# Softmax division moved per head into the attention phase on GpSimd, with an unrolled, four-deep output phase that reads finished attention rows

A Trainium2 kernel in raw Bass, reviewed for correctness before it was run.

## The reference

~~~python
import numpy as np
import jax
import jax.numpy as jnp
def _softmax(x, axis=-1):
    return jax.nn.softmax(x, axis=axis)
def _gelu(x):
    return jax.nn.gelu(x, approximate=True)
def _silu(x):
    return jax.nn.silu(x)
def _sigmoid(x):
    return jax.nn.sigmoid(x)
def _layernorm(x, axis=-1, eps=1e-05):
    m = jnp.mean(x, axis=axis, keepdims=True)
    v = jnp.var(x, axis=axis, keepdims=True)
    return (x - m) / jnp.sqrt(v + eps)
def _scatter_add(tgt, idx, src, axis=0):
    return tgt.at[idx].add(src)
def _segment_sum(src, seg, n):
    return jax.ops.segment_sum(src, seg, n)
kernel_name = 'mk_prb_d1_jaxref_r4_5b9f2b'
def setup_inputs(seed: int=0):
    np.random.seed(seed)
    _w = jnp.asarray
    def _L0_attn_setup():
        import jax, jax.numpy as jnp
        import numpy as np
        HIDDEN = 256
        HEADS = 16
        HEAD_DIM = HIDDEN // HEADS
        SCALE = HEAD_DIM ** (-0.5)
        key = jax.random.key(seed)
        ks = jax.random.split(key, 9)
        init = 1.0 / np.sqrt(HIDDEN)
        hidden_states = jax.random.normal(ks[0], (8, 256, HIDDEN), dtype=jnp.float32)
        def lin(k):
            kw, kb = jax.random.split(k)
            W = jax.random.uniform(kw, (HIDDEN, HIDDEN), jnp.float32, -init, init)
            b = jax.random.uniform(kb, (HIDDEN,), jnp.float32, -init, init)
            return (W, b)
        Wq, bq = lin(ks[1])
        Wk, bk = lin(ks[2])
        Wv, bv = lin(ks[3])
        Wo, bo = lin(ks[4])
        return {'hidden_states': hidden_states, 'Wq': Wq, 'bq': bq, 'Wk': Wk, 'bk': bk, 'Wv': Wv, 'bv': bv, 'Wo': Wo, 'bo': bo}
    _L0_attn_in = _L0_attn_setup()
    def _L0_ffn_setup():
        import jax, jax.numpy as jnp
        import numpy as np
        import math
        GOLDEN_CENTER = 1.0 / math.e
        GOLDEN_LOWER = 0.5 - math.log(4.0 / 3.0)
        GOLDEN_UPPER = 0.5
        B, T, D = (4, 512, 256)
        E = 8
        I = 1024 // (E // 2)
        def _routing_weights(x, Wr, temperature):
            inh = jax.nn.sigmoid(x @ Wr / temperature)
            in_zone = (inh >= GOLDEN_LOWER) & (inh <= GOLDEN_UPPER)
            dist = jnp.abs(inh - GOLDEN_CENTER)
            w = jnp.exp(-dist / 0.1) * in_zone.astype(x.dtype)
            wsum = w.sum(axis=-1, keepdims=True)
            no_expert = wsum < 1e-08
            fb = jnp.exp(-dist / 0.3)
            _, top2 = jax.lax.top_k(fb, 2)
            fb_mask = jax.nn.one_hot(top2, E, dtype=x.dtype).sum(axis=-2)
            fb_w = fb * fb_mask
            fb_w = fb_w / jnp.clip(fb_w.sum(axis=-1, keepdims=True), 1e-08)
            w = jnp.where(no_expert, fb_w, w)
            wsum = w.sum(axis=-1, keepdims=True)
            return w / jnp.clip(wsum, 1e-08)
        key = jax.random.key(seed)
        k = jax.random.split(key, 6)
        s_d = 1.0 / math.sqrt(D)
        s_i = 1.0 / math.sqrt(I)
        return {'x': jax.random.normal(k[0], (B, T, D), jnp.float32), 'Wg': jax.random.normal(k[1], (E, D, I), jnp.float32) * s_d, 'Wu': jax.random.normal(k[2], (E, D, I), jnp.float32) * s_d, 'Wd': jax.random.normal(k[3], (E, I, D), jnp.float32) * s_i, 'Wr': jax.random.normal(k[4], (D, E), jnp.float32) * s_d, 'temperature': jnp.ones((1,), jnp.float32)}
    _L0_ffn_in = _L0_ffn_setup()
    _d = {'L0_attn_hidden_states': _L0_attn_in['hidden_states'], 'L0_attn_Wq': _L0_attn_in['Wq'], 'L0_attn_bq': _L0_attn_in['bq'], 'L0_attn_Wk': _L0_attn_in['Wk'], 'L0_attn_bk': _L0_attn_in['bk'], 'L0_attn_Wv': _L0_attn_in['Wv'], 'L0_attn_bv': _L0_attn_in['bv'], 'L0_attn_Wo': _L0_attn_in['Wo'], 'L0_attn_bo': _L0_attn_in['bo'], 'L0_ffn_Wg': _L0_ffn_in['Wg'], 'L0_ffn_Wu': _L0_ffn_in['Wu'], 'L0_ffn_Wd': _L0_ffn_in['Wd'], 'L0_ffn_Wr': _L0_ffn_in['Wr'], 'L0_ffn_temperature': _L0_ffn_in['temperature']}
    _x0 = _d['L0_attn_hidden_states']
    _d['L0_attn_hidden_states'] = jax.random.normal(jax.random.fold_in(jax.random.key(seed), 1), (2, 4096, 256), dtype=_x0.dtype)
    del _x0
    return _d
def reference(L0_attn_hidden_states, L0_attn_Wq, L0_attn_bq, L0_attn_Wk, L0_attn_bk, L0_attn_Wv, L0_attn_bv, L0_attn_Wo, L0_attn_bo, L0_ffn_Wg, L0_ffn_Wu, L0_ffn_Wd, L0_ffn_Wr, L0_ffn_temperature):
    def _L0_attn_ref(hidden_states, Wq, bq, Wk, bk, Wv, bv, Wo, bo):
        import jax, jax.numpy as jnp
        import numpy as np
        HIDDEN = 256
        HEADS = 16
        HEAD_DIM = HIDDEN // HEADS
        SCALE = HEAD_DIM ** (-0.5)
        b, s, d = hidden_states.shape
        q = (hidden_states @ Wq.T + bq).reshape(b, s, HEADS, HEAD_DIM)
        k = (hidden_states @ Wk.T + bk).reshape(b, s, HEADS, HEAD_DIM)
        v = (hidden_states @ Wv.T + bv).reshape(b, s, HEADS, HEAD_DIM)
        q = q * SCALE
        scores = jnp.einsum('bqhd,bkhd->bhqk', q, k)
        probs = jax.nn.softmax(scores.astype(jnp.float32), axis=-1).astype(scores.dtype)
        out = jnp.einsum('bhqk,bkhd->bqhd', probs, v).reshape(b, s, d)
        return out @ Wo.T + bo
    def _L0_ffn_ref(x, Wg, Wu, Wd, Wr, temperature):
        import jax, jax.numpy as jnp
        import numpy as np
        import math
        GOLDEN_CENTER = 1.0 / math.e
        GOLDEN_LOWER = 0.5 - math.log(4.0 / 3.0)
        GOLDEN_UPPER = 0.5
        B, T, D = (4, 512, 256)
        E = 8
        I = 1024 // (E // 2)
        def _routing_weights(x, Wr, temperature):
            inh = jax.nn.sigmoid(x @ Wr / temperature)
            in_zone = (inh >= GOLDEN_LOWER) & (inh <= GOLDEN_UPPER)
            dist = jnp.abs(inh - GOLDEN_CENTER)
            w = jnp.exp(-dist / 0.1) * in_zone.astype(x.dtype)
            wsum = w.sum(axis=-1, keepdims=True)
            no_expert = wsum < 1e-08
            fb = jnp.exp(-dist / 0.3)
            _, top2 = jax.lax.top_k(fb, 2)
            fb_mask = jax.nn.one_hot(top2, E, dtype=x.dtype).sum(axis=-2)
            fb_w = fb * fb_mask
            fb_w = fb_w / jnp.clip(fb_w.sum(axis=-1, keepdims=True), 1e-08)
            w = jnp.where(no_expert, fb_w, w)
            wsum = w.sum(axis=-1, keepdims=True)
            return w / jnp.clip(wsum, 1e-08)
        weights = _routing_weights(x, Wr, temperature)
        gate = jnp.einsum('btd,edi->beti', x, Wg)
        up = jnp.einsum('btd,edi->beti', x, Wu)
        h = jax.nn.silu(gate) * up
        e_out = jnp.einsum('beti,eid->betd', h, Wd)
        out = jnp.einsum('bte,betd->btd', weights, e_out)
        return out
    x = L0_attn_hidden_states
    xn = _layernorm(x, axis=-1)
    x = x + _L0_attn_ref(xn, L0_attn_Wq, L0_attn_bq, L0_attn_Wk, L0_attn_bk, L0_attn_Wv, L0_attn_bv, L0_attn_Wo, L0_attn_bo) + _L0_ffn_ref(xn, L0_ffn_Wg, L0_ffn_Wu, L0_ffn_Wd, L0_ffn_Wr, L0_ffn_temperature)
    return x
_drawn_inputs = setup_inputs
def setup_inputs(seed=0):
    import zlib
    import numpy as np
    out = dict(_drawn_inputs(seed))
    spreads = {}
    factors = {'L0_attn_Wq': 8.0,
     'L0_attn_bq': 8.0,
     'L0_attn_Wk': 8.0,
     'L0_attn_bk': 64.0,
     'L0_attn_Wv': 6.714,
     'L0_attn_bv': 2.761,
     'L0_attn_bo': 3.59}
    for name, (base, spread) in spreads.items():
        noise = np.random.default_rng([zlib.crc32(name.encode()), seed]).standard_normal(out[name].shape)
        drawn = base * np.exp(spread * noise) if base else spread * noise
        out[name] = jnp.asarray(drawn.astype(out[name].dtype))
    for name, factor in factors.items():
        out[name] = (out[name] * factor).astype(out[name].dtype)
    return out
~~~

## The kernel before

This version passed the check below.

Parts that the change does not touch are left out, as marked.

~~~python
import concourse.bass as bass
from concourse import mybir
from contextlib import ExitStack
F32 = mybir.dt.float32
BF16 = mybir.dt.bfloat16
F32R = mybir.dt.float32r
ALU = mybir.AluOpType
ACT = mybir.ActivationFunctionType
AX = mybir.AxisListType
P = 128
B, S, D = 2, 4096, 256
H, HD = 16, 16
E, FI = 8, 256
TOK = B * S
KC = D // P
GT = 512
NG = TOK // GT
GPB = S // GT
TPG = GT // P
NT = TOK // P
HEADS = B * H
KB = S // P
QH = S // 2
QSUB = QH // GT
QT = QH // P
MAXW = 1024
MAXU = S // MAXW
UNITS = QT * MAXU
AHEAD = 16
SUPERS = 2 * B * H
TERMS = 3 * HD
ROWSM = TERMS + 2
VC = 32
PRING = 16
STB = 3
SLOTS = KB * QSUB + 1
ROWS_AT = 26
SCALE = HD ** -0.5
EPS = 1e-5
CENTER, LOWER, UPPER = 0.36787944117144233, 0.5 - 0.28768207245178085, 0.5
TINY = 1e-8
DMA = 16
def tools(nc, ctx):
    def sb(name, shape, dt):
        return ctx.enter_context(nc.sbuf_tensor(name, shape, dt))
    def pb(name, shape, dt):
        return ctx.enter_context(nc.psum_tensor(name, shape, dt))
    def sem(name):
        return ctx.enter_context(nc.semaphore(name))
    return sb, pb, sem
def wait_alone(engine, sem, value, passed):
    engine.wait_ge(sem, value)
    engine.sem_inc(passed, 1)
def product(nc, out, lhs, rhs, low_low=False):
    terms = [(a, b) for k in range(len(lhs)) for a, b in ((0, 0), (0, 1), (1, 0)) + (((1, 1),) if low_low else ())]
    terms = [(k, a, b) for k in range(len(lhs)) for a, b in terms[:len(terms) // len(lhs)]]
# ... lines 57 to 59 left out
def setup_phase(nc, a, c):
    with ExitStack() as ctx:
# ... lines 62 to 79 left out
        def _(sp):
            for n, name in enumerate(("Wq", "Wk", "Wv", "Wo")):
                sp.dma_start(wnat[:, n, :, :], a[name].rearrange("(c p) i -> p c i", p=P)).then_inc(s_w, DMA)
            sp.dma_start(bq[:, :], a["bq"].rearrange("(c p) -> p c", p=P), allow_slow_non_contiguous=True).then_inc(s_small, DMA)
            sp.dma_start(c.bk[:, :], a["bk"].rearrange("(c p) -> p c", p=P), allow_slow_non_contiguous=True).then_inc(s_small, DMA)
            sp.dma_start(c.bv[:, :], a["bv"].partition_broadcast(P)).then_inc(s_small, DMA)
            sp.dma_start(c.bo[:, :], a["bo"].partition_broadcast(P)).then_inc(s_small, DMA)
# ... lines 87 to 90 left out
        @block.gpsimd
        def _(pool):
            nc.gpsimd.memset(c.ident[:, :], 0.0).then_inc(s_zero, 1)
            nc.gpsimd.memset(c.before[:, :, :], 1.0).then_inc(s_zero, 1)
            pool.wait_ge(s_zero, 2)
            nc.gpsimd.affine_select(out=c.ident[:, :], in_=c.ident[:, :], compare_op=ALU.not_equal, fill=1.0,
                                    base=0, pattern=[[-1, P]], channel_multiplier=1).then_inc(s_id, 1)
            nc.gpsimd.affine_select(out=c.before[:, :, :], in_=c.before[:, :, :], compare_op=ALU.is_gt, fill=0.0,
                                    base=0, pattern=[[1, E], [-1, E]], channel_multiplier=0).then_inc(s_id, 1)
            pool.wait_ge(s_ehigh, 3 * 2)
            nc.gpsimd.tensor_tensor(c.experts[1][:, 2, E - 2:, :, :], raw[2][:, E - 2:, :, :], c.experts[0][:, 2, E - 2:, :, :], ALU.subtract).then_inc(s_id, 1)
        @block.tensor
        def _(pe):
            pe.wait_ge(s_id, 1)
            pe.wait_ge(s_w, 4 * DMA)
            for n in range(4):
                for i in range(KC):
                    u = KC * n + i
                    if u >= 2:
                        pe.wait_ge(s_low, u - 1)
                    for o in range(KC):
                        last = nc.tensor.transpose(psT[u % 2][:, o * P:(o + 1) * P], wnat[:, n, o, i * P:(i + 1) * P], c.ident[:, :])
                    last.then_inc(s_t, 1)
        @block.scalar
        def _(act):
            for u in range(4 * KC):
                act.wait_ge(s_t, u + 1)
                nc.scalar.activation(c.wT[u // KC][0][:, u % KC, :], psT[u % 2][:, 0:D], ACT.Identity,
                                     scale=SCALE if u < KC else 1.0).then_inc(s_high, 1)
            for n in range(3):
                act.wait_ge(s_raw[n], DMA)
                for e0 in (0, E // 2):
                    nc.scalar.activation(c.experts[0][:, n, e0:e0 + E // 2, :, :], raw[n][:, e0:e0 + E // 2, :, :], ACT.Identity).then_inc(s_ehigh, 1)
        @block.vector
        def _(dve):
            for n in range(4):
                for i in range(KC):
                    u = KC * n + i
                    dve.wait_ge(s_high, u + 1)
                    nc.vector.scalar_tensor_tensor(out=c.wT[n][1][:, i, :], in0=psT[u % 2][:, 0:D], scalar=SCALE if n == 0 else 1.0,
                                                   in1=c.wT[n][0][:, i, :].bitcast(F32), op0=ALU.mult, op1=ALU.subtract).then_inc(s_low, 1)
            dve.wait_ge(s_id, 1)
            nc.vector.memset(c.eps[:, :], EPS).then_inc(s_const, 1)
            dve.wait_ge(s_small, 6 * DMA)
            nc.vector.tensor_scalar(c.bqs[:, :], bq[:, :], SCALE, None, ALU.mult).then_inc(s_const, 1)
            nc.vector.reciprocal(c.rtemp[:, :], temp[:, :]).then_inc(s_const, 1)
            nc.vector.tensor_copy(c.wr[0][:, :, :], wr[:, :, :]).then_inc(s_const, 1)
            dve.wait_ge(s_const, 4)
# ... lines 139 to 145 left out
MISC = (("x", 0), ("x", 1), ("route", 0), ("q", 0), ("q", 1), ("k", 0), ("k", 1), ("v", 0), ("v", 1))
MISC_AFTER = {1: (0, 1), 2: (2,), 3: (3, 4), 5: (5, 6), 7: (7, 8)}
SPLITS = 2 * KC
LINKS = 25
def token_phase(nc, a, c):
    with ExitStack() as ctx:
# ... lines 152 to 344 left out
        def _(pool):
            def base_start(g, par):
                pool.wait_ge(x_loaded[par], (g // 2 + 1) * DMA)
                pool.wait_ge(base_stored[par], (g // 2 + 1) * DMA)
                for t in range(TPG):
                    ins = nc.gpsimd.tensor_tensor(base[par][:, t, :], x_in[par][:, t, :], c.bo[:, :], ALU.add)
                ins.then_inc(base_init, 1)
            def before():
                pool.sem_inc(hl_ready, 2)
                base_start(0, 0)
            def body(g, par, last, more):
                for e in range(E):
                    for half in range(KC):
                        pool.wait_ge(hh_ready, (g * E + e) * KC + half + 1)
                        nc.gpsimd.tensor_tensor(hid[e % 2][1][:, half, :], hraw[half][:, :], hid[e % 2][0][:, half, :],
                                                ALU.subtract).then_inc(hl_ready, 1)
# ... lines 361 to 364 left out
        def _(dve):
            def step(instruction, s, value):
                instruction.then_inc(s, 1)
                dve.wait_ge(s, value)
            def norm(g, par, first):
                dve.wait_ge(x_loaded[par], (g // 2 + 1) * DMA)
                for t in range(TPG):
                    ins = nc.vector.bn_stats(stats[:, t, :], x_in[par][:, t, :])
                ins.then_inc(vchain, 1)
                wait_alone(dve, vchain, g * LINKS + 1, passed)
                for t in range(TPG):
                    ins = nc.vector.bn_aggr(mv[:, t, :], stats[:, t, :])
                ins.then_inc(stats_done, 1)
                dve.wait_ge(std_done, g + 1)
                step(nc.vector.reciprocal(rstd[:, :], std[:, :]), vchain, g * LINKS + 2)
                if not first:
                    dve.wait_ge(misc_free, (g - 1) * len(MISC) + KC)
                for t in range(TPG):
                    ins = nc.vector.tensor_scalar(xn[:, t, :], x_in[par][:, t, :], mv[:, t, 0:1], rstd[:, t:t + 1],
                                                  ALU.subtract, ALU.mult)
                ins.then_inc(xn_done, 1)
            def route(g, par, n):
                count = [2]
# ... lines 388 to 396 left out
                nc.vector.tensor_scalar(z, bank[:, 0:TPG * E].rearrange("p (t e) -> p t e", e=E), c.rtemp[:, 0:1], None,
                                        ALU.mult).then_inc(misc_free, 1)
                dve.wait_ge(exp_given, g * 3 + 1)
                link(nc.vector.tensor_scalar(den, ez, 1.0, None, ALU.add))
                link(nc.vector.reciprocal(inh, den))
                link(nc.vector.tensor_scalar(off, inh, CENTER, None, ALU.subtract))
                nc.vector.scalar_tensor_tensor(out=dist, in0=off, scalar=-1.0, in1=off, op0=ALU.mult, op1=ALU.max).then_inc(dist_ready, 1)
                link(nc.vector.tensor_scalar(zone, inh, UPPER, None, ALU.is_le))
                link(nc.vector.scalar_tensor_tensor(out=zone, in0=inh, scalar=LOWER, in1=zone, op0=ALU.is_ge, op1=ALU.mult))
# ... lines 406 to 432 left out
            def misc_unit(g, par, n):
# ... lines 434 to 443 left out
                elif kind in ("q", "k"):
# ... lines 445 to 447 left out
                    nc.vector.scalar_tensor_tensor(out=part[u % 2][:, 1, :], in0=misc[(par * len(MISC) + n) % 2][:, :], scalar=bias[:, i:i + 1],
                                                   in1=part[u % 2][:, 0, :].bitcast(F32), op0=ALU.add, op1=ALU.subtract).then_inc(misc_free, 1)
                elif kind == "v":
                    dve.wait_ge(misc_full, g * len(MISC) + n + 1)
                    bank = misc[(par * len(MISC) + n) % 2]
                    dve.wait_ge(v_stored[i], (g + 1) * DMA)
                    nc.vector.tensor_tensor(v_sb[i][:, :, :], bank[:, :].rearrange("p (t d) -> p t d", d=D),
                                            c.bv[:, :].unsqueeze(1).broadcast_to([P, 2, D]), ALU.add).then_inc(misc_free, 1)
            def add_expert(g, par, e):
                idx = g * E + e
# ... lines 458 to 460 left out
                for hf in range(2):
                    dve.wait_ge(down_full, idx * 2 + hf + 1)
                    for j in range(2):
                        t = 2 * hf + j
                        ins = nc.vector.scalar_tensor_tensor(out=base[par][:, t, :], in0=down[hf][:, j, :], scalar=wts[par][:, t, e:e + 1],
                                                             in1=base[par][:, t, :], op0=ALU.mult, op1=ALU.add)
                    ins.then_inc(down_used, 1)
            def before():
                dve.sem_inc(hid_ready, 2)
# ... lines 470 to 473 left out
            def body(g, par, last, more):
                for e in range(E):
                    for half in range(KC):
                        dve.wait_ge(silu_done, (g * E + e) * KC + half + 1)
                        dve.wait_ge(hl_ready, (g * E + e) * KC + half + 1)
                        nc.vector.tensor_tensor(hraw[half][:, :], gated[half][:, :], up[half][:, :], ALU.mult).then_inc(hid_ready, 1)
                    if e:
                        add_expert(g, par, e - 1)
                    if not last:
                        if e == 0:
                            norm(g + 1, 1 - par, False)
                        for n in MISC_AFTER.get(e, ()):
                            misc_unit(g + 1, 1 - par, n)
                add_expert(g, par, E - 1)
            rolled(dve, before, body)
def attention_phase(nc, a, c):
    with ExitStack() as ctx:
        sb, pb, sem = tools(nc, ctx)
        RING = 2
        kr = [sb(f"kr{i}", [P, S], F32R) for i in range(RING)]
        qr = [sb(f"qr{i}", [P, S], F32R) for i in range(RING)]
        pr = sb("pr", [P, PRING, GT], F32)
        vst = [sb(f"vst{i}", [P, KB, VC], F32) for i in range(RING)]
        oT = sb("oT", [P, GT], F32)
        mx = [sb(f"mx{i}", [P, QT, MAXU], F32) for i in range(2)]
        nm = sb("nm", [P, QT], F32)
        nmp = sb("nmp", [P, 2, QT], F32R)
        mrow = sb("mrow", [2 * QT, P], F32R)
        sc = [pb(f"sc{i}", [P, MAXW], F32) for i in range(2)]
        st = [pb(f"st{i}", [P, GT], F32) for i in range(STB)]
        pv = pb("pv", [P, GT], F32)
        qk_loaded = sem("qk_loaded")
        v_loaded = sem("v_loaded")
        ones_set = sem("ones_set")
        v_cols = sem("v_columns_set")
        sc_full = sem("sc_full")
        sc_read = sem("sc_read")
        max_chain = sem("max_chain")
        st_full = sem("st_full")
        st_read = sem("st_read")
        rows_in = sem("rows_in")
        pv_done = sem("pv_done")
        sums_ready = sem("sums_ready")
        sums_stored = sem("sums_stored")
        passed = sem("passed_a")
        QK_LOADS = 2 * 3 * 2
        ROW_MOVES = 4
        SUM_STORES = 2 * QSUB
        PER = 2 * RING
        LAST = HEADS // RING - 1
        READ_PRE, PV_PRE, SC_PRE = STB, PRING // QSUB, 2
        block = ctx.enter_context(nc.Block())
        def rolled(engine, body):
            body(0, True, False)
            with engine.Fori(1, LAST) as i:
                body(i, False, False)
            body(LAST, False, True)
        def slot_of(kb, j, final=False):
            return QSUB * kb + j + (kb > ROWS_AT and not final)
        ROWS_SLOT = QSUB * (ROWS_AT + 1)
        @block.sync
        def _(sp):
            def load(n, par):
                for w, dst, order in ((0, qr, (0, 1, 0)), (1, kr, (0, 0, 1))):
                    for grp in range(2):
                        for term, hl in enumerate(order):
                            r0 = 64 * grp + HD * term
                            sp.dma_start(dst[par][r0:r0 + HD, :].bitcast(F32), c.parts_d[w, hl, bass.ds(n * HD, HD), :]).then_inc(qk_loaded, DMA)
            def load_v(n, par):
                sp.dma_start(vst[par][:, :, 0:HD],
                             c.v_d[bass.ds((n // H) * S, S), bass.ds((n % H) * HD, HD)].rearrange("(t p) d -> p t d", p=P)).then_inc(v_loaded, DMA)
            def rows(par, hf):
                for grp in range(2):
                    for hl in range(2):
                        r = 64 * grp + TERMS + hl
                        sp.dma_start(qr[par][r:r + 1, hf * QH:(hf + 1) * QH].bitcast(F32).rearrange("r (t q) -> r t q", q=P),
                                     mrow[hl * QT:(hl + 1) * QT, :].bitcast(F32)).then_inc(rows_in, DMA)
            def sums(s, n, hf):
                wait_alone(sp, sums_ready, s + 2, passed)
                for j in range(QSUB):
                    cols = slice(hf * QH + j * GT, hf * QH + (j + 1) * GT)
                    sp.dma_start(c.sums_d[bass.ds(n * HD, HD), cols], oT[VC * j:VC * j + HD, :]).then_inc(sums_stored, DMA)
                    sp.dma_start(c.den_d[bass.ds(n, 1), cols], oT[VC * j + HD:VC * j + HD + 1, :]).then_inc(sums_stored, DMA)
            sp.sem_inc(sums_stored, DMA)
            sp.wait_ge(ones_set, 2)
            load(0, 0)
            sp.wait_ge(v_cols, 4)
            load_v(0, 0)
            wait_alone(sp, st_read, READ_PRE + 1, passed)
            rows(0, 0)
            def body(i, first, last):
                for q in range(PER):
                    s, n, par, hf = PER * i + q, RING * i + q // 2, q // 2, q % 2
                    ending = last and q // 2 == RING - 1
                    if hf == 0 and not ending:
                        wait_alone(sp, st_full, s * SLOTS + 1, passed)
                        load(n + 1, 1 - par)
                        wait_alone(sp, pv_done, s * KB + PV_PRE, passed)
                        load_v(n + 1, 1 - par)
                    if not (ending and hf):
                        wait_alone(sp, st_read, s * SLOTS + ROWS_SLOT + 2 + READ_PRE, passed)
                        rows(par if hf == 0 else 1 - par, 1 - hf)
                    sums(s, n, hf)
            rolled(sp, body)
            sp.wait_ge(sums_stored, (SUPERS * SUM_STORES + 1) * DMA)
        @block.gpsimd
        def _(pool):
            for t in kr:
                nc.gpsimd.memset(t[:, :].bitcast(F32), 1.0).then_inc(ones_set, 1)
            for t in vst:
                nc.gpsimd.memset(t[:, :, HD:HD + 1], 1.0).then_inc(v_cols, 1)
                nc.gpsimd.memset(t[:, :, HD + 1:VC], 0.0).then_inc(v_cols, 1)
        @block.tensor
        def _(pe):
            def max_unit(g, u, par, hf):
                t, k = divmod(u, MAXU)
                q0 = hf * QH + t * P
                pe.wait_ge(sc_read, g - 1 + SC_PRE)
                for grp in range(2):
                    r0, k0 = 64 * grp, k * MAXW + grp * GT
                    last = nc.tensor.matmul(sc[u % 2][:, grp * GT:(grp + 1) * GT], qr[par][r0:r0 + TERMS, q0:q0 + P],
                                            kr[par][r0:r0 + TERMS, k0:k0 + GT], start=True, stop=True)
                last.then_inc(sc_full, 1)
            def score_pair(s, kb, j0, par, hf, final):
                x = slot_of(kb, j0, final)
                pe.wait_ge(st_read, s * SLOTS + x + 1 - STB + 2 + READ_PRE)
                for grp in range(2):
                    r0, q0 = 64 * grp, hf * QH + (j0 + grp) * GT
                    nc.tensor.matmul(st[(x + grp) % STB][:, :], kr[par][r0:r0 + ROWSM, kb * P:(kb + 1) * P],
                                     qr[par][r0:r0 + ROWSM, q0:q0 + GT], start=True, stop=True).then_inc(st_full, 1)
            def turned():
                nc.tensor.transpose(st[ROWS_SLOT % STB][0:2 * QT, 0:P], nmp[:, :, :].rearrange("p h t -> p (h t)").bitcast(F32),
                                    c.ident[:, :]).then_inc(st_full, 1)
            def times_v(s, kb, par, final):
                pe.wait_ge(st_read, s * SLOTS + slot_of(kb, QSUB - 1, final) + 2 + READ_PRE)
                for j in range(QSUB):
                    last = nc.tensor.matmul(pv[VC * j:VC * (j + 1), :], vst[par][:, kb, :], pr[:, (QSUB * kb + j) % PRING, :],
                                            start=(kb == 0), stop=(kb == KB - 1))
                last.then_inc(pv_done, 1)
            pe.sem_inc(pv_done, PV_PRE)
            pe.wait_ge(qk_loaded, QK_LOADS * DMA)
            for u in range(UNITS + 2):
                max_unit(u, u % UNITS, 0, u // UNITS)
            pe.wait_ge(max_chain, 3)
            turned()
            for u in range(UNITS + 2, UNITS + AHEAD):
                max_unit(u, u % UNITS, 0, u // UNITS)
            def body(i, first, last):
                for q in range(PER):
                    s, n, par, hf = PER * i + q, RING * i + q // 2, q // 2, q % 2
                    ending = last and q // 2 == RING - 1
                    for kb in range(KB):
                        if kb == 0:
                            pe.wait_ge(rows_in, (s + 1) * ROW_MOVES * DMA)
                        if hf == 0 and not ending and 2 * kb + AHEAD == UNITS:
                            pe.wait_ge(qk_loaded, (n + 2) * QK_LOADS * DMA)
                        for half in range(2):
                            score_pair(s, kb, 2 * half, par, hf, ending and hf)
# ... lines 632 to 635 left out
                        if kb == 0:
                            if not (first and q == 0):
                                times_v(s - 1, KB - 1, par if hf else 1 - par, False)
                            if hf == 0:
                                pe.wait_ge(v_loaded, (n + 1) * DMA)
                        else:
                            if kb == 1:
                                pe.wait_ge(sums_ready, s + 1)
                            times_v(s, kb - 1, par, ending and hf)
                        if kb == ROWS_AT and not (ending and hf):
                            pe.wait_ge(max_chain, 3 * (s + 1) + 3)
                            pe.wait_ge(st_read, s * SLOTS + ROWS_SLOT - STB + 2 + READ_PRE)
                            turned()
            rolled(pe, body)
            times_v(SUPERS - 1, KB - 1, RING - 1, True)
        @block.scalar
        def _(act):
            act.sem_inc(st_read, READ_PRE)
            act.sem_inc(sums_ready, 1)
            def rows_kept():
                nc.scalar.activation(mrow[:, :], st[ROWS_SLOT % STB][0:2 * QT, 0:P], ACT.Identity).then_inc(st_read, 1)
            def sums_kept(s):
                act.wait_ge(pv_done, (s + 1) * KB + PV_PRE)
                act.wait_ge(sums_stored, (s * SUM_STORES + 1) * DMA)
                nc.scalar.activation(oT[:, :], pv[:, :], ACT.Identity).then_inc(sums_ready, 1)
            act.wait_ge(st_full, 1)
            rows_kept()
            def body(i, first, last):
                for q in range(PER):
                    s, hf = PER * i + q, q % 2
                    for kb in range(KB):
                        act.wait_ge(pv_done, s * KB + kb + 1)
                        for j in range(QSUB):
                            x = slot_of(kb, j, last and q == PER - 1)
                            act.wait_ge(st_full, s * SLOTS + x + 2)
                            nc.scalar.activation(pr[:, (QSUB * kb + j) % PRING, :], st[x % STB][:, :], ACT.Exp).then_inc(st_read, 1)
                        if kb == 0 and not (first and q == 0):
                            sums_kept(s - 1)
                        if kb == ROWS_AT and not (last and q == PER - 1):
                            act.wait_ge(rows_in, (s + 1) * ROW_MOVES * DMA)
                            act.wait_ge(st_full, s * SLOTS + ROWS_SLOT + 2)
                            rows_kept()
            rolled(act, body)
            sums_kept(SUPERS - 1)
        @block.vector
        def _(dve):
            dve.sem_inc(sc_read, SC_PRE)
            def max_unit(g, u, par):
                dve.wait_ge(sc_full, g + 1)
                nc.vector.reduce_max(mx[par][:, u // MAXU, u % MAXU:u % MAXU + 1], sc[u % 2][:, :], AX.X).then_inc(sc_read, 1)
            def negated(s, par):
                dve.wait_ge(sc_read, (s + 1) * UNITS + SC_PRE)
                nc.vector.tensor_reduce(nm[:, :], mx[par][:, :, :], AX.X, ALU.max, negate=True).then_inc(max_chain, 1)
            def high_part(s):
                dve.wait_ge(max_chain, 3 * s + 1)
                nc.vector.tensor_copy(nmp[:, 0, :], nm[:, :]).then_inc(max_chain, 1)
            def low_part(s):
                dve.wait_ge(max_chain, 3 * s + 2)
                nc.vector.tensor_tensor(nmp[:, 1, :], nm[:, :], nmp[:, 0, :], ALU.subtract).then_inc(max_chain, 1)
            for u in range(UNITS):
                max_unit(u, u, 0)
            negated(0, 0)
            high_part(0)
            low_part(0)
            for u in range(AHEAD):
                max_unit(UNITS + u, u, 1)
            def body(i, first, last):
                for q in range(PER):
                    s = PER * i + q
                    for kb in range(KB):
                        for half in range(2):
                            u = 2 * kb + AHEAD + half
                            to = q + 1 + u // UNITS
                            if not (last and to >= PER):
                                max_unit(UNITS * (s + 1) + u, u % UNITS, to % 2)
                            if last and q == PER - 1:
                                continue
                            if u == UNITS:
                                negated(s + 1, (q + 1) % 2)
                            if u == UNITS + 1:
                                dve.wait_ge(st_full, s * SLOTS + 1)
                                high_part(s + 1)
                            if u == UNITS + 2:
                                low_part(s + 1)
            rolled(dve, body)
def output_phase(nc, a, c):
    with ExitStack() as ctx:
        sb, pb, sem = tools(nc, ctx)
        base = [sb(f"o_base{i}", [P, TPG, D], F32) for i in range(2)]
        den = [sb(f"den{i}", [P, S * H // P], F32) for i in range(B)]
        rden = [sb(f"rden{i}", [P, S * H // P], F32) for i in range(B)]
        sums = [sb(f"sums{i}", [P, KC, GT], F32) for i in range(2)]
        recs = [sb(f"recs{i}", [P, KC, GT], F32) for i in range(2)]
        attn = [sb(f"attn{i}", [P, KC, GT], F32) for i in range(2)]
        attT = [[sb(f"attT{i}{hl}", [P, KC, GT], F32R) for hl in range(2)] for i in range(2)]
        ob = [[pb(f"ob{i}{k}", [P, 2, D], F32) for k in range(2)] for i in range(2)]
        passed = sem("passed_o")
        den_in = sem("den_in")
        den_inverted = sem("den_inverted")
        rden_stored = sem("rden_stored")
        base_in = [sem(f"base_in{i}") for i in range(2)]
        sums_in = [sem(f"sums_in{i}") for i in range(2)]
        stored = [sem(f"stored{i}") for i in range(2)]
        attn_ready = sem("attn_ready")
        high_ready = sem("attT_high_ready")
        low_ready = sem("attT_low_ready")
        ob_full = sem("ob_full")
        sum_ready = sem("sum_ready")
        SUM_LOADS = KC + H
        block = ctx.enter_context(nc.Block())
        def tokens_of(dram, g):
            return dram[bass.ds(g * GT, GT), :].rearrange("(t p) d -> p t d", p=P)
        def rolled(engine, body):
            body(0, 0, True, False)
            body(1, 1, True, False)
            with engine.Fori(1, NG // 2 - 1) as gg:
                body(2 * gg, 0, False, False)
                body(2 * gg + 1, 1, False, False)
            body(NG - 2, 0, False, False)
            body(NG - 1, 1, False, True)
        @block.sync
        def _(sp):
            def load(g, par):
                b, cols = g // GPB, bass.ds((g % GPB) * GT, GT)
                for k in range(KC):
                    sp.dma_start(sums[par][:, k, :], c.sums_d[bass.ds(b * D + k * P, P), cols]).then_inc(sums_in[par], DMA)
                for h in range(H):
                    r0 = (h % (H // KC)) * HD
                    sp.dma_start(recs[par][r0:r0 + HD, h // (H // KC), :],
                                 c.rden_d[bass.ds(b * H + h, 1), cols].broadcast_to([HD, GT])).then_inc(sums_in[par], DMA)
                sp.dma_start(base[par][:, :, :], tokens_of(c.base_d, g)).then_inc(base_in[par], DMA)
            def body(g, par, first, last):
                if not last:
                    if not (first and par == 0):
                        wait_alone(sp, stored[1 - par], ((g + 1) // 2) * DMA, passed)
                        wait_alone(sp, attn_ready, g, passed)
                    load(g + 1, 1 - par)
                wait_alone(sp, sum_ready, g + 1 + 2, passed)
                sp.dma_start(tokens_of(a["out"], g), base[par][:, :, :]).then_inc(stored[par], DMA)
            for b in range(B):
                sp.dma_start(den[b][:, :], c.den_d[b * H:(b + 1) * H, :].rearrange("h (x f) -> (h x) f", x=P // H)).then_inc(den_in, DMA)
            for b in range(B):
                sp.wait_ge(den_inverted, b + 1)
                sp.dma_start(c.rden_d[b * H:(b + 1) * H, :].rearrange("h (x f) -> (h x) f", x=P // H), rden[b][:, :]).then_inc(rden_stored, DMA)
            sp.wait_ge(rden_stored, B * DMA)
            load(0, 0)
            rolled(sp, body)
            for i in range(2):
                sp.wait_ge(stored[i], (NG // 2) * DMA)
        @block.gpsimd
        def _(pool):
            def body(g, par, first, last):
                pool.wait_ge(sums_in[par], (g // 2 + 1) * SUM_LOADS * DMA)
                if not first:
                    pool.wait_ge(low_ready, (g - 1) * KC)
                for k in range(KC):
                    ins = nc.gpsimd.tensor_tensor(attn[par][:, k, :], sums[par][:, k, :], recs[par][:, k, :], ALU.mult)
                ins.then_inc(attn_ready, 1)
            rolled(pool, body)
        @block.tensor
        def _(pe):
            def body(g, par, first, last):
                pe.wait_ge(low_ready, g * KC + KC)
                pe.wait_ge(sum_ready, g + 1)
                for t in range(TPG):
                    last_mm = product(nc, ob[par][t // 2][:, t % 2, :], [[v[:, k, t * P:(t + 1) * P] for v in attT[par]] for k in range(KC)],
                                      [[v[:, k, :] for v in c.woT] for k in range(KC)])
                last_mm.then_inc(ob_full, 1)
            rolled(pe, body)
        @block.scalar
        def _(act):
            def body(g, par, first, last):
                act.wait_ge(attn_ready, g + 1)
                if not first:
                    act.wait_ge(ob_full, g - 1)
                for k in range(KC):
                    nc.scalar.activation(attT[par][0][:, k, :], attn[par][:, k, :], ACT.Identity).then_inc(high_ready, 1)
            rolled(act, body)
        @block.vector
        def _(dve):
            def low(g, par, first):
                if not first:
                    dve.wait_ge(ob_full, g - 1)
                for k in range(KC):
                    dve.wait_ge(high_ready, g * KC + k + 1)
                    nc.vector.tensor_tensor(attT[par][1][:, k, :], attn[par][:, k, :], attT[par][0][:, k, :],
                                            ALU.subtract).then_inc(low_ready, 1)
            def body(g, par, first, last):
                if not last:
                    low(g + 1, 1 - par, first and par == 0)
                dve.wait_ge(ob_full, g + 1)
                dve.wait_ge(base_in[par], (g // 2 + 1) * DMA)
                for i in range(2):
                    ins = nc.vector.tensor_tensor(base[par][:, 2 * i:2 * i + 2, :], ob[par][i][:, :, :], base[par][:, 2 * i:2 * i + 2, :], ALU.add)
                ins.then_inc(sum_ready, 1)
            dve.sem_inc(sum_ready, 2)
            for b in range(B):
                dve.wait_ge(den_in, B * DMA)
                nc.vector.reciprocal(rden[b][:, :], den[b][:, :]).then_inc(den_inverted, 1)
            low(0, 0, True)
            rolled(dve, body)
class Kept:
    pass
def layer(nc, x, Wq, bq, Wk, bk, Wv, bv, Wo, bo, Wg, Wu, Wd, Wr, temperature, out):
    a = {"x": x.rearrange("b s d -> (b s) d"), "Wq": Wq, "bq": bq, "Wk": Wk, "bk": bk, "Wv": Wv, "bv": bv, "Wo": Wo, "bo": bo,
         "Wg": Wg, "Wu": Wu, "Wd": Wd, "Wr": Wr, "temperature": temperature, "out": out.rearrange("b s d -> (b s) d")}
    c = Kept()
    c.parts_d = nc.dram_tensor("parts_d", (2, 2, B * D, S), F32, kind="Internal").ap()
    c.sums_d = nc.dram_tensor("sums_d", (B * D, S), F32, kind="Internal").ap()
    c.den_d = nc.dram_tensor("den_d", (HEADS, S), F32, kind="Internal").ap()
    c.rden_d = nc.dram_tensor("rden_d", (HEADS, S), F32, kind="Internal").ap()
    c.base_d = nc.dram_tensor("base_d", (TOK, D), F32, kind="Internal").ap()
    c.v_d = nc.dram_tensor("v_d", (TOK, D), F32, kind="Internal").ap()
    with ExitStack() as ctx:
        sb, _, _ = tools(nc, ctx)
        c.ident = sb("ident", [P, P], F32)
        c.woT = [sb(f"woT{hl}", [P, KC, D], F32R) for hl in range(2)]
        with ExitStack() as early_ctx:
            sb, _, _ = tools(nc, early_ctx)
            c.experts = [sb(f"experts{hl}", [P, 3, E, KC, FI], F32R) for hl in range(2)]
            c.wT = [[sb(f"wT{n}{hl}", [P, KC, D], F32R) for hl in range(2)] for n in range(3)] + [c.woT]
            c.wr = [sb(f"wr{hl}", [P, KC, E], F32R) for hl in range(2)]
            c.before = sb("before", [P, E, E], F32)
            c.bk, c.bqs = (sb(n, [P, KC], F32) for n in ("bk", "bqs"))
            c.bv, c.bo = sb("bv", [P, D], F32), sb("bo", [P, D], F32)
            c.rtemp, c.eps = (sb(n, [P, 1], F32) for n in ("rtemp", "eps"))
            setup_phase(nc, a, c)
            token_phase(nc, a, c)
        attention_phase(nc, a, c)
        output_phase(nc, a, c)
_INS = ["L0_attn_hidden_states", "L0_attn_Wq", "L0_attn_bq", "L0_attn_Wk", "L0_attn_bk", "L0_attn_Wv", "L0_attn_bv", "L0_attn_Wo",
        "L0_attn_bo", "L0_ffn_Wg", "L0_ffn_Wu", "L0_ffn_Wd", "L0_ffn_Wr", "L0_ffn_temperature"]
def kernel(**inputs):
# ... lines 869 to 873 left out
    for name in _INS:
        arr = _np.ascontiguousarray(inputs[name])
        arrays[f"in_{name}"] = arr
        args.append(nc.dram_tensor(f"in_{name}", arr.shape, mybir.dt.from_np(arr.dtype), kind="ExternalInput").ap())
    args.append(nc.dram_tensor("out_0", (B, S, D), F32, kind="ExternalOutput").ap())
# ... lines 879 to 881 left out
~~~

## The change

Dividing the attention sums by the softmax denominators used to happen in the output phase, which loaded sixteen broadcast reciprocal rows per token group. The new version does this head by head during the attention phase, where GpSimd is idle. GpSimd loads the head's denominators, VectorE inverts them at `DIVIDE_AT`, and GpSimd broadcasts, multiplies and stores the result to `attn_d`. The output phase then only loads `attn_d` and `base_d` through four-deep rings, splits the rows into high and low parts, multiplies by `Wo`, adds and stores, with loads on the sync queue and stores on the GpSimd queue.

~~~diff
--- before.py
+++ after.py
@@ -34,8 +34,9 @@
 PRING = 16
 STB = 3
 SLOTS = KB * QSUB + 1
 ROWS_AT = 26
+DIVIDE_AT = 14
 SCALE = HD ** -0.5
 EPS = 1e-5
 CENTER, LOWER, UPPER = 0.36787944117144233, 0.5 - 0.28768207245178085, 0.5
 TINY = 1e-8
@@ -498,8 +499,12 @@
         mx = [sb(f"mx{i}", [P, QT, MAXU], F32) for i in range(2)]
         nm = sb("nm", [P, QT], F32)
         nmp = sb("nmp", [P, 2, QT], F32R)
         mrow = sb("mrow", [2 * QT, P], F32R)
+        den = sb("den", [P, S // P], F32)
+        rden = sb("rden", [P, S // P], F32)
+        recs = sb("recs", [P, GT], F32)
+        whole = sb("whole", [P, GT], F32)
         sc = [pb(f"sc{i}", [P, MAXW], F32) for i in range(2)]
         st = [pb(f"st{i}", [P, GT], F32) for i in range(STB)]
         pv = pb("pv", [P, GT], F32)
         qk_loaded = sem("qk_loaded")
@@ -514,8 +519,14 @@
         rows_in = sem("rows_in")
         pv_done = sem("pv_done")
         sums_ready = sem("sums_ready")
         sums_stored = sem("sums_stored")
+        den_in = sem("den_in")
+        den_inverted = sem("den_inverted")
+        rden_stored = sem("rden_stored")
+        parts_in = sem("sums_and_reciprocals_in")
+        divided = sem("divided")
+        attn_stored = sem("attn_stored")
         passed = sem("passed_a")
         QK_LOADS = 2 * 3 * 2
         ROW_MOVES = 4
         SUM_STORES = 2 * QSUB
@@ -582,8 +593,23 @@
                 nc.gpsimd.memset(t[:, :].bitcast(F32), 1.0).then_inc(ones_set, 1)
             for t in vst:
                 nc.gpsimd.memset(t[:, :, HD:HD + 1], 1.0).then_inc(v_cols, 1)
                 nc.gpsimd.memset(t[:, :, HD + 1:VC], 0.0).then_inc(v_cols, 1)
+            def divide(n):
+                wait_alone(pool, sums_stored, ((n + 1) * 2 * SUM_STORES + 1) * DMA, passed)
+                nc.gpsimd.dma_start(den[:, :], c.den_d[bass.ds(n, 1), :].rearrange("o (p f) -> (o p) f", p=P)).then_inc(den_in, DMA)
+                wait_alone(pool, den_inverted, n + 1, passed)
+                nc.gpsimd.dma_start(c.rden_d[bass.ds(n, 1), :].rearrange("o (p f) -> (o p) f", p=P), rden[:, :]).then_inc(rden_stored, DMA)
+                nc.gpsimd.dma_start(whole[:, :], c.sums_d[bass.ds(n * HD, HD), :].rearrange("r (x t) -> r x t", t=GT)).then_inc(parts_in, DMA)
+                wait_alone(pool, rden_stored, (n + 1) * DMA, passed)
+                nc.gpsimd.dma_start(recs[:, :], c.rden_d[bass.ds(n, 1), :].rearrange("o (x t) -> o x t", t=GT).broadcast_to([HD, S // GT, GT])).then_inc(parts_in, DMA)
+                wait_alone(pool, parts_in, (n + 1) * 2 * DMA, passed)
+                nc.gpsimd.tensor_tensor(whole[:, :], whole[:, :], recs[:, :], ALU.mult).then_inc(divided, 1)
+                wait_alone(pool, divided, n + 1, passed)
+                nc.gpsimd.dma_start(c.attn_d[bass.ds(n * HD, HD), :].rearrange("r (x t) -> r x t", t=GT), whole[:, :]).then_inc(attn_stored, DMA)
+                wait_alone(pool, attn_stored, (n + 1) * DMA, passed)
+            with pool.Fori(0, HEADS) as n:
+                divide(n)
         @block.tensor
         def _(pe):
             def max_unit(g, u, par, hf):
                 t, k = divmod(u, MAXU)
@@ -691,8 +717,13 @@
                 nc.vector.tensor_copy(nmp[:, 0, :], nm[:, :]).then_inc(max_chain, 1)
             def low_part(s):
                 dve.wait_ge(max_chain, 3 * s + 2)
                 nc.vector.tensor_tensor(nmp[:, 1, :], nm[:, :], nmp[:, 0, :], ALU.subtract).then_inc(max_chain, 1)
+            def inverted(n):
+                dve.wait_ge(den_in, (n + 1) * DMA)
+                if not isinstance(n, int) or n:
+                    dve.wait_ge(rden_stored, n * DMA)
+                nc.vector.reciprocal(rden[:, :], den[:, :]).then_inc(den_inverted, 1)
             for u in range(UNITS):
                 max_unit(u, u, 0)
             negated(0, 0)
             high_part(0)
@@ -716,125 +747,84 @@
                                 dve.wait_ge(st_full, s * SLOTS + 1)
                                 high_part(s + 1)
                             if u == UNITS + 2:
                                 low_part(s + 1)
+                        if kb == DIVIDE_AT and q % 2 == 0 and not (first and q == 0):
+                            inverted(RING * i + q // 2 - 1)
             rolled(dve, body)
+            inverted(HEADS - 1)
 def output_phase(nc, a, c):
     with ExitStack() as ctx:
         sb, pb, sem = tools(nc, ctx)
-        base = [sb(f"o_base{i}", [P, TPG, D], F32) for i in range(2)]
-        den = [sb(f"den{i}", [P, S * H // P], F32) for i in range(B)]
-        rden = [sb(f"rden{i}", [P, S * H // P], F32) for i in range(B)]
-        sums = [sb(f"sums{i}", [P, KC, GT], F32) for i in range(2)]
-        recs = [sb(f"recs{i}", [P, KC, GT], F32) for i in range(2)]
-        attn = [sb(f"attn{i}", [P, KC, GT], F32) for i in range(2)]
+        DEEP = 4
+        base = [sb(f"o_base{i}", [P, TPG, D], F32) for i in range(DEEP)]
+        attn = [sb(f"attn{i}", [P, KC, GT], F32) for i in range(DEEP)]
         attT = [[sb(f"attT{i}{hl}", [P, KC, GT], F32R) for hl in range(2)] for i in range(2)]
         ob = [[pb(f"ob{i}{k}", [P, 2, D], F32) for k in range(2)] for i in range(2)]
-        passed = sem("passed_o")
-        den_in = sem("den_in")
-        den_inverted = sem("den_inverted")
-        rden_stored = sem("rden_stored")
-        base_in = [sem(f"base_in{i}") for i in range(2)]
-        sums_in = [sem(f"sums_in{i}") for i in range(2)]
-        stored = [sem(f"stored{i}") for i in range(2)]
-        attn_ready = sem("attn_ready")
+        base_in = [sem(f"base_in{i}") for i in range(DEEP)]
+        attn_in = [sem(f"attn_in{i}") for i in range(DEEP)]
+        stored = [sem(f"stored{i}") for i in range(DEEP)]
         high_ready = sem("attT_high_ready")
         low_ready = sem("attT_low_ready")
         ob_full = sem("ob_full")
         sum_ready = sem("sum_ready")
-        SUM_LOADS = KC + H
         block = ctx.enter_context(nc.Block())
         def tokens_of(dram, g):
-            return dram[bass.ds(g * GT, GT), :].rearrange("(t p) d -> p t d", p=P)
-        def rolled(engine, body):
-            body(0, 0, True, False)
-            body(1, 1, True, False)
-            with engine.Fori(1, NG // 2 - 1) as gg:
-                body(2 * gg, 0, False, False)
-                body(2 * gg + 1, 1, False, False)
-            body(NG - 2, 0, False, False)
-            body(NG - 1, 1, False, True)
+            return dram[g * GT:(g + 1) * GT, :].rearrange("(t p) d -> p t d", p=P)
         @block.sync
         def _(sp):
-            def load(g, par):
-                b, cols = g // GPB, bass.ds((g % GPB) * GT, GT)
-                for k in range(KC):
-                    sp.dma_start(sums[par][:, k, :], c.sums_d[bass.ds(b * D + k * P, P), cols]).then_inc(sums_in[par], DMA)
-                for h in range(H):
-                    r0 = (h % (H // KC)) * HD
-                    sp.dma_start(recs[par][r0:r0 + HD, h // (H // KC), :],
-                                 c.rden_d[bass.ds(b * H + h, 1), cols].broadcast_to([HD, GT])).then_inc(sums_in[par], DMA)
-                sp.dma_start(base[par][:, :, :], tokens_of(c.base_d, g)).then_inc(base_in[par], DMA)
-            def body(g, par, first, last):
-                if not last:
-                    if not (first and par == 0):
-                        wait_alone(sp, stored[1 - par], ((g + 1) // 2) * DMA, passed)
-                        wait_alone(sp, attn_ready, g, passed)
-                    load(g + 1, 1 - par)
-                wait_alone(sp, sum_ready, g + 1 + 2, passed)
-                sp.dma_start(tokens_of(a["out"], g), base[par][:, :, :]).then_inc(stored[par], DMA)
-            for b in range(B):
-                sp.dma_start(den[b][:, :], c.den_d[b * H:(b + 1) * H, :].rearrange("h (x f) -> (h x) f", x=P // H)).then_inc(den_in, DMA)
-            for b in range(B):
-                sp.wait_ge(den_inverted, b + 1)
-                sp.dma_start(c.rden_d[b * H:(b + 1) * H, :].rearrange("h (x f) -> (h x) f", x=P // H), rden[b][:, :]).then_inc(rden_stored, DMA)
-            sp.wait_ge(rden_stored, B * DMA)
-            load(0, 0)
-            rolled(sp, body)
-            for i in range(2):
-                sp.wait_ge(stored[i], (NG // 2) * DMA)
+            for g in range(NG):
+                i, b, c0 = g % DEEP, g // GPB, (g % GPB) * GT
+                if g >= DEEP:
+                    sp.wait_ge(low_ready, (g - DEEP + 1) * KC)
+                sp.dma_start(attn[i][:, :, :], c.attn_d[b * D:(b + 1) * D, c0:c0 + GT].rearrange("(k p) t -> p k t", p=P)).then_inc(attn_in[i], DMA)
+                if g >= DEEP:
+                    sp.wait_ge(stored[i], (g // DEEP) * DMA)
+                sp.dma_start(base[i][:, :, :], tokens_of(c.base_d, g)).then_inc(base_in[i], DMA)
+            for i in range(DEEP):
+                sp.wait_ge(stored[i], (NG // DEEP) * DMA)
         @block.gpsimd
         def _(pool):
-            def body(g, par, first, last):
-                pool.wait_ge(sums_in[par], (g // 2 + 1) * SUM_LOADS * DMA)
-                if not first:
-                    pool.wait_ge(low_ready, (g - 1) * KC)
-                for k in range(KC):
-                    ins = nc.gpsimd.tensor_tensor(attn[par][:, k, :], sums[par][:, k, :], recs[par][:, k, :], ALU.mult)
-                ins.then_inc(attn_ready, 1)
-            rolled(pool, body)
+            for g in range(NG):
+                pool.wait_ge(sum_ready, g + 1)
+                nc.gpsimd.dma_start(tokens_of(a["out"], g), base[g % DEEP][:, :, :]).then_inc(stored[g % DEEP], DMA)
         @block.tensor
         def _(pe):
-            def body(g, par, first, last):
-                pe.wait_ge(low_ready, g * KC + KC)
-                pe.wait_ge(sum_ready, g + 1)
+            for g in range(NG):
+                pe.wait_ge(low_ready, (g + 1) * KC)
+                if g >= 2:
+                    pe.wait_ge(sum_ready, g - 1)
                 for t in range(TPG):
-                    last_mm = product(nc, ob[par][t // 2][:, t % 2, :], [[v[:, k, t * P:(t + 1) * P] for v in attT[par]] for k in range(KC)],
-                                      [[v[:, k, :] for v in c.woT] for k in range(KC)])
-                last_mm.then_inc(ob_full, 1)
-            rolled(pe, body)
+                    last = product(nc, ob[g % 2][t // 2][:, t % 2, :], [[v[:, k, t * P:(t + 1) * P] for v in attT[g % 2]] for k in range(KC)],
+                                   [[v[:, k, :] for v in c.woT] for k in range(KC)])
+                last.then_inc(ob_full, 1)
         @block.scalar
         def _(act):
-            def body(g, par, first, last):
-                act.wait_ge(attn_ready, g + 1)
-                if not first:
+            for g in range(NG):
+                act.wait_ge(attn_in[g % DEEP], (g // DEEP + 1) * DMA)
+                if g >= 2:
                     act.wait_ge(ob_full, g - 1)
                 for k in range(KC):
-                    nc.scalar.activation(attT[par][0][:, k, :], attn[par][:, k, :], ACT.Identity).then_inc(high_ready, 1)
-            rolled(act, body)
+                    nc.scalar.activation(attT[g % 2][0][:, k, :], attn[g % DEEP][:, k, :], ACT.Identity).then_inc(high_ready, 1)
         @block.vector
         def _(dve):
-            def low(g, par, first):
-                if not first:
+            def low(g):
+                if g >= 2:
                     dve.wait_ge(ob_full, g - 1)
                 for k in range(KC):
                     dve.wait_ge(high_ready, g * KC + k + 1)
-                    nc.vector.tensor_tensor(attT[par][1][:, k, :], attn[par][:, k, :], attT[par][0][:, k, :],
+                    nc.vector.tensor_tensor(attT[g % 2][1][:, k, :], attn[g % DEEP][:, k, :], attT[g % 2][0][:, k, :],
                                             ALU.subtract).then_inc(low_ready, 1)
-            def body(g, par, first, last):
-                if not last:
-                    low(g + 1, 1 - par, first and par == 0)
+            low(0)
+            for g in range(NG):
+                if g + 1 < NG:
+                    low(g + 1)
                 dve.wait_ge(ob_full, g + 1)
-                dve.wait_ge(base_in[par], (g // 2 + 1) * DMA)
+                dve.wait_ge(base_in[g % DEEP], (g // DEEP + 1) * DMA)
                 for i in range(2):
-                    ins = nc.vector.tensor_tensor(base[par][:, 2 * i:2 * i + 2, :], ob[par][i][:, :, :], base[par][:, 2 * i:2 * i + 2, :], ALU.add)
+                    ins = nc.vector.tensor_tensor(base[g % DEEP][:, 2 * i:2 * i + 2, :], ob[g % 2][i][:, :, :],
+                                                  base[g % DEEP][:, 2 * i:2 * i + 2, :], ALU.add)
                 ins.then_inc(sum_ready, 1)
-            dve.sem_inc(sum_ready, 2)
-            for b in range(B):
-                dve.wait_ge(den_in, B * DMA)
-                nc.vector.reciprocal(rden[b][:, :], den[b][:, :]).then_inc(den_inverted, 1)
-            low(0, 0, True)
-            rolled(dve, body)
 class Kept:
     pass
 def layer(nc, x, Wq, bq, Wk, bk, Wv, bv, Wo, bo, Wg, Wu, Wd, Wr, temperature, out):
     a = {"x": x.rearrange("b s d -> (b s) d"), "Wq": Wq, "bq": bq, "Wk": Wk, "bk": bk, "Wv": Wv, "bv": bv, "Wo": Wo, "bo": bo,
@@ -843,8 +833,9 @@
     c.parts_d = nc.dram_tensor("parts_d", (2, 2, B * D, S), F32, kind="Internal").ap()
     c.sums_d = nc.dram_tensor("sums_d", (B * D, S), F32, kind="Internal").ap()
     c.den_d = nc.dram_tensor("den_d", (HEADS, S), F32, kind="Internal").ap()
     c.rden_d = nc.dram_tensor("rden_d", (HEADS, S), F32, kind="Internal").ap()
+    c.attn_d = nc.dram_tensor("attn_d", (B * D, S), F32, kind="Internal").ap()
     c.base_d = nc.dram_tensor("base_d", (TOK, D), F32, kind="Internal").ap()
     c.v_d = nc.dram_tensor("v_d", (TOK, D), F32, kind="Internal").ap()
     with ExitStack() as ctx:
         sb, _, _ = tools(nc, ctx)
~~~

## The check

The check is the build for the chip, then a run in the instruction-level simulator with its race detector on. The run must end, and the outputs must be finite and agree with the reference within bounds. The ways it can end:

A. it passes
B. a data race: two accesses to the same memory (SBUF, PSUM or DRAM) that nothing orders, a PSUM bank conflict among them
C. a semaphore race: a wait that different increments can meet, or an increment or clear that is not ordered with a wait and can change what the wait sees
D. deadlock or hang: instructions wait on each other for ever, whether the build finds the cycle, the simulator stops, or the run times out
E. NaN or inf turns up in an output or on the way
F. wrong values: finite, but they differ from the reference by more than the check allows
G. a read of memory that was never written or still holds another tile's data, or an access out of bounds
H. the build refuses the kernel: no space, an operand or instruction that the hardware rules do not allow, or a check of the builder such as low-precision accumulation
I. the chip stops the program with an error

## The review, before the run

**Start of a division.** GpSimd waits on `sums_stored` for `((n + 1) * 2 * SUM_STORES + 1) * DMA`. The initial 16 plus eight stores of 16 per super over 2(n+1) supers gives 256n+272, the same number. Later stores cannot fill in early: `sums_kept(2n+2)` waits for that same total before the next `sums_ready`. For n=31 the wait is 8208, which sync also reaches at its end.

**Deadlock through VectorE.** `inverted(n)` blocks VectorE in super 2n+2 after kb 14.
- It needs `sums(2n+1)`, which follows `sums_kept(2n+1)`. ScalarE runs that at kb 0 of super 2n+2.
- TensorE passes kb 1 only after the same `sums_ready`. VectorE has already served score-maximum units through u=45, so nothing at kb 0 or 1 needs the blocked VectorE.
- Sync's `sums(2n+1)` precedes every wait of iteration 2n+2 in its program order.
- Calls: i=0 gives n=0; i=1..15 give 2i-1 and 2i, so 0..30. The tail gives 31. That makes 32 against 32 GpSimd trips.

**Single buffers in `divide`.**
- `den`: reloaded only after `den_inverted` n+1. VectorE reads it after `den_in` (n+1)*16.
- `rden`: written after `rden_stored` n*16. Its store is issued after `den_inverted`.
- `rden_d`: read back only after `rden_stored` (n+1)*16. The DMA page of the Trainium skill requires that wait, because sharing a queue does not order the two transfers.
- `whole` and `recs`: two loads share `parts_in`, but the wait is for both totals, (n+1)*32. The multiply is closed by `divided` and the store by `attn_stored`, both before the next trip.
- `passed` gains a second incrementing engine, but nothing waits on it.

**Layout.** `whole` partition r*8+x holds row r, columns x*512 onwards. `recs` comes from `[1,8,512]` broadcast to `[16,8,512]`, giving `rden_d[n, x*512+t]` on the same partition. `den` and `rden` use the same p*32+f mapping. Row n*16+d equals b*256+h*16+d, so `"(k p) t -> p k t"` reproduces the old `sums` layout. All 4096 columns of `den_d` and `sums_d` are written (four `j` by two `hf`), so nothing unwritten is read.

**Output phase, NG=16, DEEP=4.**
- `attn[i]` reload waits `low_ready` (g-3)*2, the end of `low(g-4)`. That follows ScalarE's read through `high_ready`.
- `base[i]` reload waits `stored[i]` (g//4)*16, the store of g-4. The final waits of 64 match four stores per slot.
- `attT[g % 2]`: both writers wait `ob_full` g-1, when TensorE has finished g-2.
- `ob[g % 2]`: TensorE waits `sum_ready` g-1, VectorE's add of g-2. The old pre-increment of 2 is gone and every wait on `sum_ready` was adjusted.
- VectorE runs `low(g+1)` before add g. It needs `ob_full` g and ScalarE's `high_ready` for group g+1, and TensorE's g-1 depends only on earlier groups. When sync waits for store g-4, loads through g-1 are already issued, so no cycle forms.
- Phase boundary: GpSimd waits for its last `attn_stored` inside the block.

**Space and banks.** Attention adds about 4.25 KiB per partition to roughly 112 KiB. PSUM stays at eight banks there, four in output. Each `ob` tile fills one 2 KiB bank, and semaphores separate TensorE from VectorE.

**Numerics.** The same reciprocal, the same GpSimd multiply and the same high/low split are used, so values should not change.

**Least trusted place.** The DMAs between `whole[:, :]` or `recs[:, :]`, `[128,512]`, and DRAM views of `[16,8,512]` have equal element counts but different ranks. The broadcast side cannot be merged to 128 rows. The passing kernel already copies `[16,128]` into `[1,16,128]` in `rows`, though there only a unit dimension differs. The DMA page describes each side as carrying its own pattern. The SBUF side keeps partitions in dimension 0, so addressing is sound if the builder accepts the shapes. Name reuse such as `"den"` against hidden token-phase lines is a smaller build risk.

Chances: A 82%, B 4%, C 3%, D 3%, E 0.5%, F 1.5%, G 1%, H 4.5%, I 0.5%.

Forecast: A.

## The result

The version passed the check. It also gave the right result on a Trainium2 chip.

## Why

The riskiest place is VectorE blocking inside the attention loop. `inverted(n)` sits, for n = 0 to 30, after the score-maximum units of kb 14 in super 2n+2. It waits at `dve.wait_ge(den_in, (n + 1) * DMA)`.

- GpSimd loads `den` only after `sums_stored` reaches 256n + 272.
- Sync issues the last stores behind that count in `sums(2n+1)`, which ends its trip for super 2n+1.
- ScalarE releases those stores in `sums_kept(2n+1)`, placed after kb 0 of super 2n+2.
- TensorE's last product for super 2n+1 comes at kb 0 of super 2n+2.

By kb 14 VectorE has read units through u = 45, so nothing at kb 0 needs the blocked engine. The previous division adds no cycle either. Its `inverted(n - 1)` is earlier in VectorE's order, and the rest of `divide(n - 1)` waits only on DMAs and GpSimd.

One super earlier would close a cycle. With `inverted(n)` at kb 14 of super 2n+1, VectorE would stop before the later maxima of that super. `turned()` at `ROWS_AT` waits on `max_chain`, which VectorE feeds after its kb 14. TensorE would then never reach kb 0 of super 2n+2, where the awaited sums are finished. That variant was not run. The TensorE lines that issue the in-loop maxima are not printed, but this argument needs only `turned()`.

The call count matches: head 0 in the first body, 1 to 30 over i = 1 to 15, and 31 after the loop. GpSimd makes 32 trips with `with pool.Fori(0, HEADS) as n:`. One missing call would leave GpSimd waiting on `den_inverted`.

The four buffers are single, and here each reuse comes after a closing wait.

- `den` is reloaded after `den_inverted` n + 1.
- `rden` is rewritten after `dve.wait_ge(rden_stored, n * DMA)`.
- `recs` is reloaded after `divided`.
- `whole` is reloaded after `attn_stored`.

Two loads share `parts_in`, and the wait takes both totals, `(n + 1) * 2 * DMA`. A wait for 16 more could have been met by a mixture of partial completions from the two loads.

The DRAM round trip of the reciprocals is closed by `wait_alone(pool, rden_stored, (n + 1) * DMA, passed)` before the broadcast load. The Trainium skill's "DMA: Bandwidth & Descriptors" page says queue order alone does not make an earlier write visible to a later read.

The layouts agree. `den` and `rden` use one p*32+f mapping both ways. `whole` and `recs` both put row r, block x on partition r*8+x. Different splits would have paired sums with other positions' reciprocals and given finite wrong values.

In the output phase each ring slot has its release.

- `attn` is reloaded after `sp.wait_ge(low_ready, (g - DEEP + 1) * KC)`.
- `base` is reloaded after `stored[i]` reaches `(g // DEEP) * DMA`.
- `ob` is overwritten after `pe.wait_ge(sum_ready, g - 1)`, which VectorE's add of group g - 2 meets.

The old initial increment of 2 on `sum_ready` went together with the offsets in its waits. Keeping it with the new waits would have let GpSimd store groups two adds too early.

The pass shows that the builder took the `[128, 512]` against `[16, 8, 512]` transfers. It does not show the error margin or whether the change is faster. It also does not test any other value of `DIVIDE_AT`.

## On a chip

A simulator pass leaves timing open, and here the chip run also gave the right result, though no time is shown. By the Trainium skill's "SBUF — State Buffer" page, GpSimd cannot write DMA descriptors while VectorE runs a two-port mode, so the new GpSimd DMAs may be slowed on the chip; whether that happens here is not shown.

## The review in hindsight

The forecast was right. The deciding step was the item on deadlock through VectorE, which placed `inverted(n)` in super 2n+2, placed `sums_kept(2n+1)` at kb 0 of that super, and counted the served units "through u=45". The count "32 against 32 GpSimd trips" and the buffer-by-buffer waits covered the rest of the exchange between GpSimd and VectorE.

There is one small gap. The deadlock item never says that GpSimd must have finished `divide(n - 1)` before it can serve `divide(n)`. The code closes this: `inverted(n - 1)` is earlier in VectorE's order, and everything after it in `divide` waits only on DMAs and GpSimd's own multiply.

The least trusted place, the transfers between operands of different rank, was fairly marked as depending on the builder. The pass settles it.

## What to carry to other kernels

When work from a later phase moves into a loop where engines already wait on each other, place each new blocking wait in its engine's order. Then check that everything it depends on lies at or before a point the other engines reach without the blocked one. Count the calls on one engine against the trips on the other, peeled first and last bodies included. Where DMAs in flight share a semaphore, wait for their joint total, and put a completion wait between a DRAM write and the DMA that reads it back.
